# A change to a kernel

A Trainium2 kernel in Tile for eight cores. Each change is traced through the code before it is run; then its result is given, and at the end why.

## The inputs

From the reference program:

~~~python
kernel_name = 'mk_conv_preact_d2_conv_nhwc256_f8c1e7'
~~~

The reference program's inputs, by name, type and shape, before any split over the cores:

~~~text
x: bfloat16 [1, 128, 256, 256]
L0_conv_ln_w: bfloat16 [128, 256, 256]
L0_conv_ln_b: bfloat16 [128, 256, 256]
L0_conv_wq: bfloat16 [256, 128]
L0_conv_wk: bfloat16 [256, 128]
L0_conv_wv: bfloat16 [256, 128]
L0_conv_wb: bfloat16 [4, 128]
L0_conv_wg_w: bfloat16 [256, 128]
L0_conv_wg_b: bfloat16 [256]
L0_conv_wrep_w: bfloat16 [128, 256]
L0_conv_wrep_b: bfloat16 [128]
L1_conv_nonbatched_bias: bfloat16 [1, 8, 256, 256]
L1_conv_Wq: bfloat16 [256, 256]
L1_conv_Wk: bfloat16 [256, 256]
L1_conv_Wv: bfloat16 [256, 256]
L1_conv_Wg: bfloat16 [256, 256]
L1_conv_gating_bias: bfloat16 [256]
L1_conv_Wo: bfloat16 [256, 256]
L1_conv_bo: bfloat16 [256]
~~~

## The kernel

This version passes the check below. Parts that the changes do not touch are left out, as marked.

~~~python
import concourse.bass as bass
import concourse.tile as tile
from concourse import mybir
from concourse.libnrt import ArmIdentity
from concourse.masks import make_identity
from concourse.kernels.custom_comms.mesh import (
    tile_mesh_allgather_device,
    tile_mesh_alltoall_device,
)
from concourse.kernels.custom_comms.operand import get_peer_info
dt = mybir.dt
ACT = mybir.ActivationFunctionType
ALU = mybir.AluOpType
AX = mybir.AxisListType
NB_MAX = 48.0
BIAS_MAX = 30.0
REC_MAX = 1e18
REC_MIN = 1e-33
BF, FH, F32, FR = dt.bfloat16, dt.float16, dt.float32, dt.float32r
GROUPS = [list(range(8))]
CORE3 = ("core_a", "core_b", "hbm")
ROWS = 32
CH = 16
def input_shard_spec():
    return {
        "x": (None, None, CORE3, None),
        "L0_conv_ln_w": (None, CORE3, None),
        "L0_conv_ln_b": (None, CORE3, None),
    }
def kernel(tc, ins, outs):
    nc = tc.nc
    out = outs[0]
    PE, DVE, SC, POOL = nc.tensor, nc.vector, nc.scalar, nc.gpsimd
    stage = nc.dram_tensor("gather_stage", [8, CH, 256, 256], BF)
    with tc.sbuf_pool(name="const", bufs=1) as cp:
        id_b = cp.tile([128, 128], BF, name="id_b")
        id_h = cp.tile([128, 128], FH, name="id_h")
        ones_b = cp.tile([128, 128], BF, name="ones_b")
        ones_n = cp.tile([128, 128], BF, name="ones_n")
# ... lines 40 to 43 left out
        shift = cp.tile([128, 1], F32, name="shift")
        DVE.memset(shift[:], -20.0)
        shift1 = cp.tile([128, 1], F32, name="shift1")
        DVE.memset(shift1[:], 20.0)
        w1 = {n: cp.tile([128, 2, 256], BF, name="w1_" + n) for n in ("q", "k", "v", "g", "o")}
        nbT = cp.tile([128, 8, 2, 256], BF, name="nbT")
        gb1 = cp.tile([128, 2], F32, name="gb1")
        bo1 = cp.tile([128, 2], F32, name="bo1")
        bn2 = cp.tile([128, 2, 8, 6], F32, name="bn2")
        recs = cp.tile([128, 2 * ROWS, 4], F32, name="recs")
        lw = cp.tile([128, ROWS, 256], BF, name="lw", tag="A")
        raw1 = cp.tile([128, 13, 2, 256], BF, name="raw1")
        gbr = cp.tile([128, 4], BF, name="gbr")
        blk = cp.tile([128, 128], F32, name="blk")
        blk3 = blk[:].rearrange("p (g e) -> p g e", e=8)
        POOL.memset(blk[:], 1.0 / 64.0)
        POOL.affine_select(out=blk3, in_=blk3, compare_op=ALU.is_ge, fill=0.0, base=0,
                           pattern=[[-8, 16], [0, 8]], channel_multiplier=1)
        POOL.affine_select(out=blk3, in_=blk3, compare_op=ALU.is_ge, fill=0.0, base=7,
                           pattern=[[8, 16], [0, 8]], channel_multiplier=-1)
        Mp = [cp.tile([128, 2, 4, 32], BF, name=f"Mp{a}") for a in range(4)]
        for m in Mp:
            POOL.memset(m[:], 0.0)
        dummy = cp.tile([128, 2], F32, name="dummy")
        rmax = cp.tile([128, 2], F32, name="rmax")
        nbmax = cp.tile([128, 9], F32, name="nbmax")
        doubts = cp.tile([128, 4], F32, name="doubts")
        flag = cp.tile([128, 1], mybir.dt.int32, name="flag")
        ones_f = cp.tile([128, 128], F32, name="ones_f")
# ... lines 73 to 77 left out
        ):
            def bank(shape, dtype=F32, name="m"):
                return ps.tile(shape, dtype, name=name, tag="m", bufs=4)
            def pair_bank(shape, name="S"):
                return ps.tile(shape, F32, name=name, tag="S", bufs=2)
            x = lp.tile([128, ROWS, 256], BF, name="x")
            lb = lp.tile([128, ROWS, 256], BF, name="lb", tag="B")
            with tc.manual_schedule(engines={mybir.EngineType.SP}):
# ... lines 86 to 90 left out
                wqT = lp.tile([128, 256], FH, name="wqT")
                wkT = lp.tile([128, 256], FH, name="wkT")
                wgT = lp.tile([128, 256], FH, name="wgT")
                wvT = lp.tile([128, 256], FH, name="wvT")
                wbT = lp.tile([128, 4], FH, name="wbT")
                wrT = lp.tile([128, 2, 128], BF, name="wrT")
# ... lines 97 to 100 left out
                raw["wr"] = lp.tile([128, 256], BF, name="raw_wr")
                gb0 = lp.tile([128, 2], BF, name="gb0")
                gb0h = lp.tile([128, 2], F32, name="gb0h")
                rb0 = lp.tile([128, 128], BF, name="rb0")
                acc = [bank([128, 512], name=f"acc{a}") for a in range(2)]
                for t in range(16):
                    sq = wp.tile([128, 512], BF, name="sq", bufs=3)
# ... lines 108 to 114 left out
                st = lp.tile([128, 64], F32, name="st")
# ... lines 116 to 122 left out
                stall = lp.tile([128, 8, 64], F32, name="stall", tag="ga")
                tile_mesh_allgather_device(tc, stall[:], st[:], "R p f -> S p R f", replica_groups=GROUPS)
                DVE.tensor_copy(lb[:, 16:24, :8], stall[:, :, :8])
                raw["wb"] = lp.tile([4, 128], BF, name="raw_wb")
# ... lines 127 to 129 left out
                for n in ("wv", "wg_w", "wq", "wk"):
                    raw[n] = lp.tile([128, 2, 128], BF, name="raw_" + n)
# ... lines 132 to 143 left out
            tot = lp.tile([128, 64], F32, name="tot")
            DVE.tensor_reduce(tot[:], stall[:].rearrange("p r f -> p f r"), AX.X, ALU.add)
            mean, ex2 = tot[:, :32], tot[:, 32:]
            var = lp.tile([128, 32], F32, name="var")
            u = lp.tile([128, 32], F32, name="u")
            ratio = lp.tile([128, 32], F32, name="ratio")
            lnv = lp.tile([128, 1], F32, name="lnv")
            ma = lp.tile([128, 32], F32, name="ma")
# ... lines 152 to 155 left out
            DVE.tensor_tensor(ratio[:], ratio[:], var[:], ALU.mult)
            DVE.tensor_reduce(lnv[:], ratio[:], AX.X, ALU.add)
            DVE.tensor_scalar(lnv[:], lnv[:], 1.0 / 32.0, 1e-5, ALU.mult, ALU.add)
            SC.activation(u[:], u[:], ACT.Sqrt, scale=lnv[:])
            SC.activation(dummy[:], u[:, :2], ACT.Exp, scale=0.0)
            sd, u = u, lp.tile([128, 32], F32, name="u2")
            DVE.reciprocal(u[:], sd[:])
            DVE.scalar_tensor_tensor(ma[:], mean, -1.0, u[:], ALU.mult, ALU.mult)
            xl = lp.tile([128, ROWS * 256], FH, name="xl")
            xl3 = xl[:].rearrange("p (r j) -> p r j", j=256)
            vx = lp.tile([128, ROWS, 2, 4, 65], FH, name="vx")
            POOL.memset(vx[:, :, :, :, 64:65], 2.0)
            bloc = lp.tile([128, 2, 4, ROWS], FH, name="bloc")
            pbias = [bank([128, ROWS, 4], name="pbias") for _ in range(2)]
            wrp = lp.tile([128, 4, 64], BF, name="wrp")
            def centre(g):
                js = slice(8 * g, 8 * g + 8)
                if 6 <= g < 22:
                    SC.activation(
                        xl3[:, :, js], x[:, :, js], ACT.Identity, bias=ma[:, g : g + 1], scale=u[:, g : g + 1]
                    )
                else:
                    DVE.tensor_scalar(
                        xl3[:, :, js], x[:, :, js], mean[:, g : g + 1], u[:, g : g + 1], ALU.subtract, ALU.mult
                    )
            def affine(k, op, halves=((0, ROWS),)):
                w, o = ((lw, ALU.mult), (lb, ALU.add))[op]
                js = slice(64 * k, 64 * k + 64)
                for r0, r1 in halves:
                    eng = POOL if k == 3 else DVE
                    eng.tensor_tensor(xl3[:, r0:r1, js], xl3[:, r0:r1, js], w[:, r0:r1, js], o)
                if op == 0:
                    for t in range(4):
                        wb = bank([128, 512], name="warm1")
                        PE.matmul(wb[:], id_h[:], xl3[:, 8 * t : 8 * t + 8, js], start=True, stop=True)
            def weights():
                for n, dst, sc in (("wq", wqT, 0.125), ("wk", wkT, 1.0), ("wv", wvT, 1.0), ("wg_w", wgT, 1.0)):
                    pt = bank([128, 256], BF)
                    for t in range(2):
                        PE.transpose(pt[:, t * 128 : t * 128 + 128], raw[n][:, t], id_b[:])
                    SC.activation(dst[:], pt[:], ACT.Copy, scale=sc)
            def weights_out():
                DVE.tensor_scalar(gb0h[:], gb0[:], 0.5, None, ALU.mult)
                DVE.tensor_copy(wrp[:], raw["wr"][:].rearrange("o (c h) -> o h c", h=4))
                pt = bank([128, 2, 128], BF)
                for t in range(2):
                    PE.transpose(pt[:, t], wrp[:, 2 * t : 2 * t + 2].rearrange("o h c -> o (h c)"), id_b[:])
                DVE.tensor_copy(wrT[:], pt[:])
            def pair_bias(jt):
                for r in range(ROWS):
                    k0 = 256 * r + 128 * jt
                    PE.matmul(pbias[jt][:, r], xl[:, k0 : k0 + 128], wbT[:], start=True, stop=True)
                DVE.tensor_copy(bloc[:, jt], pbias[jt][:].rearrange("p r h -> p h r"))
            def values(r):
                if r % 4 == 0:
                    pv = pair_bank([128, 2, 2, 256], name="pv")
                    pvs = [pv[:, 0], pv[:, 1]]
                else:
                    pvs = [bank([128, 2, 256], name="pv1")[:] for q in range(2)]
                for q in range(2):
                    for jt in range(2):
                        k0 = 256 * (r + q) + 128 * jt
                        PE.matmul(pvs[q][:, jt], xl[:, k0 : k0 + 128], wvT[:], start=True, stop=True)
                if r % 4 == 0:
                    SC.copy(
                        vx[:, r : r + 2, :, :, :64].rearrange("p q t h c -> p (q t) h c"),
                        pv[:].rearrange("p q t (h c) -> p (q t) h c", h=4),
                    )
                else:
                    for q in range(2):
                        DVE.tensor_copy(vx[:, r + q, :, :, :64], pvs[q].rearrange("p t (h c) -> p t h c", h=4))
            EVERY = {
                mybir.EngineType.PE, mybir.EngineType.Activation, mybir.EngineType.DVE, mybir.EngineType.Pool,
            }
            with tc.manual_schedule(engines=EVERY):
                for g in [*range(24, 32), *range(8), *range(22, 24), *range(8, 22)]:
                    centre(g)
                affine(3, 0, ((0, 16), (16, 32)))
                affine(0, 0)
                affine(1, 0)
                affine(3, 1, ((16, 32), (0, 16)))
                affine(0, 1, ((16, 32), (0, 16)))
                affine(2, 0)
                affine(1, 1)
                affine(2, 1)
                pt = bank([128, 4], BF)
                PE.transpose(pt[:], raw["wb"][:], id_b[:4, :4])
                SC.copy(wbT[:], pt[:])
                pair_bias(0)
                weights()
                pair_bias(1)
                ball = lp.tile([128, 8, 256], FH, name="ball", tag="ga")
# ... lines 248 to 250 left out
                for r in range(0, ROWS, 2):
                    values(r)
                    if r == 8:
                        weights_out()
            def prepare(k):
                if k < 5:
                    pt = bank([128, 2, 2, 128], BF)
                    for jt in range(2):
                        for t in range(2):
                            PE.transpose(pt[:, jt, t], raw1[:, 8 + k, t, 128 * jt : 128 * jt + 128], id_b[:])
                    SC.copy(w1["qkvgo"[k]][:], pt[:].rearrange("p j t e -> p j (t e)"))
                elif k < 13:
                    h = k - 5
                    pt = bank([128, 2, 256], BF)
                    for kt in range(2):
                        for t in range(2):
                            PE.transpose(
                                pt[:, kt, 128 * t : 128 * t + 128], raw1[:, h, t, 128 * kt : 128 * kt + 128], id_b[:]
                            )
                    if h % 4:
                        SC.activation(nbT[:, h], pt[:], ACT.Exp)
                    else:
                        SC.copy(nbT[:, h], pt[:])
            top = lp.tile([128, 2], F32, name="top")
# ... lines 275 to 280 left out
            biasT = lp.tile([128, 2, 256], FH, name="biasT")
            biasE = lp.tile([128, 4, 2, 256], BF, name="biasE")
            def expand(h):
                src = ball[:].rearrange("p R (t h r) -> p h t R r", t=2, h=4)[:, h]
                if h == 0:
                    DVE.tensor_copy(biasT[:].rearrange("p t (R r) -> p t R r", R=8), src)
                else:
                    SC.activation(biasE[:, h].rearrange("p t (R r) -> p t R r", R=8), src, ACT.Exp)
            x1 = cp.tile([128, 2, 8, 2, CH, 16], FH, name="x1", tag="A")
            N0 = 2 * ROWS
            qs, ks, gts, Ps, os_, ogs = {}, {}, {}, {}, {}, {}
            qk = lp.tile([128, 2, 2, 2, 512], FR, name="qk", tag="B")
            Xs = []
            def swap(h):
                if h == 0:
                    Xs.append(cp.tile([128, 2, 8, 2, CH, 16], FH, name="X", tag="X"))
                X = Xs[0]
                tile_mesh_alltoall_device(
                    tc,
                    X[:, h].rearrange("p s j c i -> p s (j c i)"),
                    x1[:, h].rearrange("p s j c i -> p s (j c i)"),
                    replica_groups=GROUPS,
                )
            def gate(rr, g):
                if g == 0:
                    gts[rr] = wp.tile([128, 2, 512], FH, name="gT", bufs=6)
                pg = bank([128, 512], name="pg")
                PE.matmul(
                    pg[:], wgT[:, 128 * g : 128 * g + 128], xl[:, 512 * rr : 512 * rr + 512], start=True, stop=True
                )
                SC.activation(gts[rr][:, g], pg[:], ACT.Tanh, bias=gb0h[:, g : g + 1], scale=0.5)
            def project(rr, part):
                if part == 0:
                    qs[rr] = qk[:, 0, rr % 2]
                    ks[rr] = qk[:, 1, rr % 2]
                g = part // 2
                w, dst = ((wqT, qs[rr]), (wkT, ks[rr]))[part % 2]
                pq = bank([128, 512], name="pq")
                PE.matmul(
                    pq[:], w[:, 128 * g : 128 * g + 128], xl[:, 512 * rr : 512 * rr + 512], start=True, stop=True
                )
                if part % 2:
                    SC.copy(dst[:, g], pq[:])
                else:
                    DVE.tensor_copy(dst[:, g], pq[:])
            def scores(u):
                r, g = u // 2, u % 2
                qT, kT, c0 = qs[r // 2], ks[r // 2], 256 * (r % 2)
                S = pair_bank([128, 2, 2, 256])
                if g == 0:
                    PE.matmul(S[:, 0], id_h[:], biasT[:], start=True, stop=False)
                for kt in range(2):
                    for b in range(2):
                        pp = slice(64 * b, 64 * b + 64)
                        PE.matmul(
                            S[:, b, kt],
                            kT[pp, g, c0 + 128 * kt : c0 + 128 * kt + 128],
                            qT[pp, g, c0 : c0 + 256],
                            start=b + g > 0,
                            stop=b + g > 0 or kt == 1,
                        )
                Ps[u] = wp.tile([128, 2, 2, 256], BF, name="P", bufs=4)
                SC.activation(Ps[u][:], S[:], ACT.Exp, bias=shift[:])
            def scale(u):
                POOL.tensor_tensor(Ps[u][:, 1], Ps[u][:, 1], biasE[:, 2 * (u % 2) + 1], ALU.mult)
                if u % 2 == 1:
                    DVE.tensor_tensor(Ps[u][:, 0], Ps[u][:, 0], biasE[:, 2], ALU.mult)
            def average(u):
                r, g = u // 2, u % 2
                P = Ps.pop(u)
                if g == 0:
                    os_[r] = wp.tile([128, 2, 4, 64], FH, name="o")
                O = bank([128, 2, 2, 65], name="O")
                for qt in range(2):
                    for b in range(2):
                        for kt in range(2):
                            PE.matmul(
                                O[:, qt, b],
                                P[:, b, kt, 128 * qt : 128 * qt + 128],
                                vx[:, r, kt, 2 * g + b],
                                start=kt == 0,
                                stop=kt == 1,
                            )
                rec = recs[:, u].rearrange("p (t b) -> p t b", t=2)
                DVE.reciprocal(rec, O[:, :, :, 64])
                return O
            def divide(u, O):
                r, g = u // 2, u % 2
                rec = recs[:, u].rearrange("p (t b) -> p t b", t=2)
                DVE.tensor_tensor(
                    os_[r][:, :, 2 * g : 2 * g + 2],
                    O[:, :, :, :64],
                    rec.unsqueeze(3).to_broadcast([128, 2, 2, 64]),
                    ALU.mult,
                )
            def turn(r):
                o = os_.pop(r)
                oT = bank([128, 2, 256], FH, name="oT")
                for g in range(2):
                    for qt in range(2):
                        PE.transpose(
                            oT[:, g, 128 * qt : 128 * qt + 128],
                            o[:, qt, 2 * g : 2 * g + 2].rearrange("p h c -> p (h c)"),
                            id_h[:],
                        )
                ogs[r] = wp.tile([128, 2, 256], FH, name="og")
                DVE.scalar_tensor_tensor(
                    ogs[r][:], gts[r // 2][:, :, 256 * (r % 2) : 256 * (r % 2) + 256], 1.0, oT[:], ALU.add, ALU.mult
                )
# ... lines 390 to 406 left out
            ALL = {
                mybir.EngineType.PE, mybir.EngineType.Activation, mybir.EngineType.DVE, mybir.EngineType.Pool,
            }
            with tc.manual_schedule(engines=ALL):
                for part in range(4):
                    project(0, part)
                for rr in range(2):
                    for g in range(2):
                        gate(rr, g)
# ... lines 416 to 421 left out
                for u in range(N0 + 4):
                    if u + 1 < N0:
                        scores(u + 1)
                    if 0 <= u - 1 < N0:
                        O = average(u - 1)
                    if u // 4 + 1 < ROWS // 2:
                        project(u // 4 + 1, u % 4)
                    if u % 2 == 0 and u // 4 + 2 < ROWS // 2:
                        gate(u // 4 + 2, u % 4 // 2)
                    if 0 <= u - 1 < N0:
                        divide(u - 1, O)
                    if u % 2 == 1 and 0 <= u // 2 - 1 < ROWS:
                        turn(u // 2 - 1)
                    if u % 2 == 0 and 0 <= u // 2 - 2 < ROWS:
                        finish_row(u // 2 - 2)
                        if u // 2 - 2 == 15:
# ... lines 438 to 455 left out
        ):
            def bank(shape, dtype=F32, name="m"):
                return ps.tile(shape, dtype, name=name, tag="m", bufs=4)
            mvx = lp.tile([128, 5], F32, name="mvx")
            mv = mvx[:, :4].rearrange("p (a b) -> p a b", a=2)
            DVE.tensor_reduce(mvx[:, 4:5], doubts[:, 1:4], AX.X, ALU.add)
            tmp = lp.tile([128, 2], F32, name="tmp")
# ... lines 463 to 466 left out
            mva = lp.tile([128, 8, 5], F32, name="mva")
# ... lines 468 to 471 left out
            X = Xs[0]
            for h in range(8):
                DVE.tensor_reduce(
                    nbmax[:, h : h + 1],
                    raw1[:, h].rearrange("p t k -> p (t k)"),
                    AX.X,
                    ALU.max,
                    apply_absolute_value=True,
                )
            ms = lp.tile([128, 5], F32, name="ms")
            DVE.tensor_reduce(ms[:], mva[:].rearrange("p r f -> p f r"), AX.X, ALU.add)
            pst = bank([128, 2, 2])
            PE.matmul(pst[:].rearrange("p a b -> p (a b)"), blk[:], ms[:, :4], start=True, stop=True)
            gs = lp.tile([128, 2, 2], F32, name="gs")
            DVE.tensor_copy(gs[:], pst[:])
            rj = lp.tile([128, 2], F32, name="rj")
# ... lines 488 to 493 left out
            SC.activation(rj[:], rj[:], ACT.Sqrt)
            SC.activation(dummy[:], rj[:], ACT.Exp, scale=0.0)
            sd, rj = rj, lp.tile([128, 2], F32, name="rj2")
            DVE.reciprocal(rj[:], sd[:])
            pf = bank([128, 1], name="pf")
            DVE.tensor_reduce(nbmax[:, 8:9], nbmax[:, :8], AX.X, ALU.max)
            DVE.tensor_scalar(doubts[:, 0:1], nbmax[:, 8:9], NB_MAX, None, ALU.is_gt)
            DVE.tensor_tensor(doubts[:, 0:1], doubts[:, 0:1], ms[:, 4:5], ALU.add)
            PE.matmul(pf[:], ones_f[:], doubts[:, 0:1], start=True, stop=True)
            DVE.tensor_scalar(flag[:], pf[:], 0.0, None, ALU.is_gt)
            V = lp.tile([128, CH, 2, 8, 33], FH, name="V")
            POOL.memset(V[:, :, :, :, 32:33], 2.0)
            xn = lp.tile([128, 2, CH, 256], FH, name="xn")
            def normalise(c0, c1):
                for jt in range(2):
                    for h in range(2):
                        DVE.tensor_scalar(
                            xn[:, jt, c0:c1].rearrange("p c (s h i) -> p h s c i", s=8, h=2)[:, h],
                            X[:, h, :, jt, c0:c1],
                            gs[:, jt, 0:1],
                            rj[:, jt : jt + 1],
                            ALU.subtract,
                            ALU.mult,
                        )
            widen = lp.tile([128, 2, 128], FH, name="widen")
            offset = lp.tile([128, 2, 128], F32, name="offset")
            row = lp.tile([128, 256], F32, name="row")
            def residual():
                for jt in range(2):
                    POOL.tensor_scalar(widen[:, jt], id_h[:], sd[:, jt : jt + 1], None, ALU.mult)
                    POOL.tensor_scalar(
                        offset[:, jt], ones_f[:], gs[:, jt, 0:1], bo1[:, jt : jt + 1], ALU.mult, ALU.add
                    )
                    POOL.tensor_tensor(ident[:, jt], ones_f[:], id_h[:], ALU.mult)
            def residual_row():
                pr = bank([128, 256], name="pr")
                for jt in range(2):
                    PE.matmul(
                        pr[:, 128 * jt : 128 * jt + 128], offset[:, jt], ident[:, jt], start=True, stop=True
                    )
                SC.copy(row[:], pr[:])
            ident = lp.tile([128, 2, 128], F32, name="ident")
            with tc.collective(replica_groups=GROUPS, shared_outs=[stage[:]], sems=8, alternate_barrier_sems=True) as cc:
# ... lines 537 to 539 left out
                def arms():
                    for arm in tc.SwitchCoreId([mybir.EngineType.Pool], n=128):
                        rank = arm.logical % 8
                        yield arm, rank, arm.logical - rank
# ... lines 544 to 575 left out
                def where(n):
                    return n // 4, (n // 2) % 2, n % 2
                def project(c2, part):
                    if part == 0:
                        qs[c2] = wp.tile([128, 2, 2, 256], FH, name="qT1", bufs=3)
                        ks[c2] = wp.tile([128, 2, 2, 256], FH, name="kT1", bufs=3)
                        gs_[c2] = wp.tile([128, 2, 2, 256], FH, name="gT1", bufs=3)
                    if part < 6:
                        n, dst = (("q", qs[c2]), ("k", ks[c2]), ("g", gs_[c2]))[part // 2]
                        e = part % 2
                        pq = bank([128, 512], name="pq")
                        for jt in range(2):
                            PE.matmul(
                                pq[:],
                                w1[n][:, jt, 128 * e : 128 * e + 128],
                                xn[:, jt, 2 * c2 : 2 * c2 + 2].rearrange("p c i -> p (c i)"),
                                start=jt == 0,
                                stop=jt == 1,
                            )
                        d = dst[:, e].rearrange("p c i -> p (c i)")
                        if n == "q":
                            SC.activation(d, pq[:], ACT.Copy, scale=32.0**-0.5)
                        elif n == "k":
                            SC.copy(d, pq[:])
                        else:
                            SC.activation(d, pq[:], ACT.Tanh, bias=gb1[:, e : e + 1], scale=0.5)
                    else:
                        c = 2 * c2 + part - 6
                        pv = bank([128, 2, 256], name="pv")
                        for it in range(2):
                            for jt in range(2):
                                PE.matmul(
                                    pv[:, it],
                                    xn[:, jt, c, 128 * it : 128 * it + 128],
                                    w1["v"][:, jt],
                                    start=jt == 0,
                                    stop=jt == 1,
                                )
                        SC.copy(V[:, c, :, :, :32], pv[:].rearrange("p t (h d) -> p t h d", h=8))
                def scores(n1, n2):
# ... lines 616 to 618 left out
                    if two:
                        c, g, hp = where(n2)
                        for b in range(2):
                            S2[b] = ps.tile([128, 2, 256], F32, name="S2", tag="S2", bufs=2)
# ... lines 623 to 635 left out
                    if one:
                        for b in range(2):
                            S1[b] = ps.tile([128, 2, 256], F32, name="S1", tag="S1", bufs=2)
# ... lines 639 to 663 left out
                    if two:
                        P = Ps[n2] = wp.tile([128, 2, 2, 256], BF, name="P1", bufs=5)
# ... lines 666 to 671 left out
                    if one:
                        c, g, hp = where(n1)
                        m = Mp[(n1 // 2) % 4]
                        for b in range(2):
                            DVE.tensor_reduce(m[:, :, 2 * hp + b, 0], S1[b][:], AX.X, ALU.max, negate=True)
                def scale(n):
                    c, g, hp = where(n)
                    if hp:
                        POOL.tensor_tensor(Ps[n][:, 0], Ps[n][:, 0], nbT[:, 4 * g + 2], ALU.mult)
                def turn_max(G):
                    MT = bank([128, 256], BF, name="MT")
                    m = Mp[G % 4]
                    for qt in range(2):
                        PE.transpose(
                            MT[:, 128 * qt : 128 * qt + 128], m[:, qt].rearrange("p h e -> p (h e)"), id_b[:]
                        )
                    Mss[G] = wp.tile([128, 256], BF, name="Ms")
                    SC.copy(Mss[G][:], MT[:])
                def average(n):
                    c, g, hp = where(n)
                    P = Ps.pop(n)
                    if g == 0 and hp == 0:
                        os_[c] = wp.tile([128, 2, 256], FH, name="o1")
                    if hp == 0:
                        Os[n // 2] = bank([128, 2, 4, 33], name="O")
                    O = Os[n // 2]
                    for qt in range(2):
                        for b in range(2):
                            for kt in range(2):
                                PE.matmul(
                                    O[:, qt, 2 * hp + b],
                                    P[:, b, kt, 128 * qt : 128 * qt + 128],
                                    V[:, c, kt, 4 * g + 2 * hp + b],
                                    start=kt == 0,
                                    stop=kt == 1,
                                )
                    if hp == 1:
                        rec = wp.tile([128, 2, 4], F32, name="rec1")
                        DVE.reciprocal(rec[:], O[:, :, :, 32])
                        recs1[n // 2] = rec
                def divide(n):
                    c, g, hp = where(n)
                    if hp == 1:
                        O, rec = Os.pop(n // 2), recs1.pop(n // 2)
                        DVE.tensor_tensor(
                            os_[c][:, :, 128 * g : 128 * g + 128].rearrange("p t (h d) -> p t h d", h=4),
                            O[:, :, :, :32],
                            rec[:].unsqueeze(3).to_broadcast([128, 2, 4, 32]),
                            ALU.mult,
                        )
                def turn(c):
                    o = os_.pop(c)
                    oT = bank([128, 2, 256], FH, name="oT")
                    for g in range(2):
                        for qt in range(2):
                            PE.transpose(
                                oT[:, g, 128 * qt : 128 * qt + 128], o[:, qt, 128 * g : 128 * g + 128], id_h[:]
                            )
                    ogs[c] = wp.tile([128, 2, 256], FH, name="og1")
                    DVE.scalar_tensor_tensor(ogs[c][:], gs_[c // 2][:, :, c % 2], 1.0, oT[:], ALU.add, ALU.mult)
                def finish_channel(c):
                    og = ogs.pop(c)
                    ot = wp.tile([128, 2, 256], BF, name="ot", bufs=3)
# ... lines 735 to 752 left out
                with tc.manual_schedule(engines=ALL):
# ... lines 754 to 758 left out
                    for n in range(-4, N1 + 4):
# ... lines 760 to 771 left out
                        c = n // 4 - 1
# ... lines 773 to 788 left out
def exact(tc, ins, out):
    nc = tc.nc
    PE, DVE, SC, POOL = nc.tensor, nc.vector, nc.scalar, nc.gpsimd
    stage = nc.dram_tensor("gather_exact", [8, 8, 128, 1024], BF)
    with tc.sbuf_pool(name="x_const", bufs=1) as cp:
        id_b = cp.tile([128, 128], BF, name="id_b")
        id_h = cp.tile([128, 128], FH, name="id_h")
        ones_b = cp.tile([128, 128], BF, name="ones_b")
# ... lines 797 to 799 left out
        w1 = {n: cp.tile([128, 2, 256], BF, name="w1_" + n) for n in ("q", "k", "v", "g", "o")}
        Mp = [cp.tile([128, 2, 4, 32], BF, name=f"Mp{a}") for a in range(4)]
        for m in Mp:
            POOL.memset(m[:], 0.0)
        gb1 = cp.tile([128, 2], F32, name="gb1")
        bo1 = cp.tile([128, 256], BF, name="bo1")
        x1 = cp.tile([128, 8, 2, CH, ROWS], FH, name="x1")
        bn2 = cp.tile([128, 2, 8, 6], F32, name="bn2")
# ... lines 808 to 811 left out
        ):
            def bank(shape, dtype=F32, name="m"):
                return ps.tile(shape, dtype, name=name, tag="m", bufs=4)
            def pair_bank(shape, name="S"):
                return ps.tile(shape, F32, name=name, tag="S", bufs=2)
            x = lp.tile([128, ROWS, 256], BF, name="x")
            for t in range(4):
                nc.sync.dma_start(x[:, 8 * t : 8 * t + 8], ins["x"][0, :, 8 * t : 8 * t + 8])
            wqT = lp.tile([128, 256], FR, name="wqT")
            wkT = lp.tile([128, 256], FR, name="wkT")
            wgT = lp.tile([128, 256], FR, name="wgT")
            wvT = lp.tile([128, 256], FR, name="wvT")
            wbT = lp.tile([128, 4], FR, name="wbT")
            wrT = lp.tile([128, 2, 128], BF, name="wrT")
            raw = {}
            for n in ("wq", "wk", "wv", "wg_w"):
                raw[n] = lp.tile([128, 2, 128], BF, name="raw_" + n)
                nc.scalar.dma_start(raw[n][:], ins["L0_conv_" + n][:].rearrange("(t p) c -> p t c", p=128))
            raw["wb"] = lp.tile([4, 128], BF, name="raw_wb")
            nc.scalar.dma_start(raw["wb"][:], ins["L0_conv_wb"][:, :])
            raw["wr"] = lp.tile([128, 256], BF, name="raw_wr")
            nc.scalar.dma_start(raw["wr"][:], ins["L0_conv_wrep_w"][:, :])
            gb0 = lp.tile([128, 2], BF, name="gb0")
            nc.scalar.dma_start(gb0[:], ins["L0_conv_wg_b"][:].rearrange("(t p) -> p t", p=128))
            gb0h = lp.tile([128, 2], F32, name="gb0h")
            DVE.tensor_scalar(gb0h[:], gb0[:], 0.5, None, ALU.mult)
            rb0 = lp.tile([128, 128], BF, name="rb0")
# ... lines 839 to 848 left out
            wrp = lp.tile([128, 4, 64], BF, name="wrp")
# ... lines 850 to 854 left out
            for t in range(16):
                sq = wp.tile([128, 512], BF, name="sq")
# ... lines 857 to 860 left out
            st = lp.tile([128, 64], F32, name="st")
# ... lines 862 to 868 left out
            stall = lp.tile([128, 8, 64], F32, name="stall", tag="ga")
            tile_mesh_allgather_device(tc, stall[:], st[:], "R p f -> S p R f", replica_groups=GROUPS)
            tot = lp.tile([128, 64], F32, name="tot")
# ... lines 872 to 874 left out
            var = lp.tile([128, 32], F32, name="var")
            u = lp.tile([128, 32], F32, name="u")
            ratio = lp.tile([128, 32], F32, name="ratio")
            lnv = lp.tile([128, 1], F32, name="lnv")
# ... lines 879 to 887 left out
            mj = lp.tile([128, 256], F32, name="mj")
            aj = lp.tile([128, 256], F32, name="aj")
# ... lines 890 to 893 left out
            xl = lp.tile([128, ROWS * 256], FR, name="xl")
            vx = lp.tile([128, 64, 4, 65], FH, name="vx")
            gT = lp.tile([128, 2, ROWS * 256], FH, name="gT")
            POOL.memset(vx[:, :, :, 64:65], 1.0)
            pb = pair_bank([128, 64, 4], name="pb")
            for t in range(8):
                r = slice(4 * t, 4 * t + 4)
                lw = wp.tile([128, 4, 256], BF, name="lw")
                lb = wp.tile([128, 4, 256], BF, name="lb")
                nc.sync.dma_start(lw[:], ins["L0_conv_ln_w"][:, r])
                nc.sync.dma_start(lb[:], ins["L0_conv_ln_b"][:, r])
                t1 = wp.tile([128, 4, 256], F32, name="t1")
# ... lines 906 to 929 left out
            bloc = lp.tile([128, 2, 4, ROWS], FH, name="bloc")
# ... lines 931 to 933 left out
            ball = lp.tile([128, 8, 256], FH, name="ball", tag="ga")
# ... lines 935 to 937 left out
            biasT = lp.tile([128, 4, 2, 256], FH, name="biasT")
# ... lines 939 to 943 left out
            biasN = lp.tile([128, 4, 2, 256], FH, name="biasN")
# ... lines 945 to 952 left out
            for rr in range(ROWS // 2):
                qT = wp.tile([128, 2, 512], FR, name="qT")
                kT = wp.tile([128, 2, 512], FR, name="kT")
# ... lines 956 to 961 left out
                for r2 in range(2):
                    r = 2 * rr + r2
                    o = wp.tile([128, 2, 4, 64], FH, name="o")
                    m = Mp[r % 4]
                    for h in range(4):
                        pp = slice(64 * (h % 2), 64 * (h % 2) + 64)
                        S = bank([128, 2, 256], name="S1")
# ... lines 969 to 978 left out
                    MT = bank([128, 256], BF, name="MT")
# ... lines 980 to 983 left out
                    Ms = wp.tile([128, 256], BF, name="Ms0")
                    SC.copy(Ms[:], MT[:])
                    for g in range(2):
                        S = pair_bank([128, 2, 2, 256])
# ... lines 988 to 1011 left out
                        P = wp.tile([128, 2, 2, 256], BF, name="P", bufs=3)
                        SC.activation(P[:], S[:], ACT.Exp)
                        O = bank([128, 2, 2, 65])
# ... lines 1015 to 1024 left out
                        den = wp.tile([128, 2, 2], F32, name="den")
                        rec = wp.tile([128, 2, 2], F32, name="rec")
# ... lines 1027 to 1042 left out
                    og = wp.tile([128, 2, 256], FH, name="og")
# ... lines 1044 to 1065 left out
        ):
            def bank(shape, dtype=F32, name="m"):
                return ps.tile(shape, dtype, name=name, tag="m", bufs=4)
            def pair_bank(shape, name="S"):
                return ps.tile(shape, F32, name=name, tag="S", bufs=2)
            nbT = lp.tile([128, 8, 2, 256], BF, name="nbT")
            nbN = lp.tile([128, 8, 2, 256], BF, name="nbN")
            for n, key in (("q", "Wq"), ("k", "Wk"), ("v", "Wv"), ("g", "Wg"), ("o", "Wo")):
                rw = wp.tile([128, 2, 256], BF, name="rw")
# ... lines 1075 to 1090 left out
            gbr = lp.tile([128, 2], BF, name="gbr")
# ... lines 1092 to 1094 left out
            blk = lp.tile([128, 128], F32, name="blk")
# ... lines 1096 to 1101 left out
            mv = lp.tile([128, 2, 2], F32, name="mv")
            tmp = lp.tile([128, 2], F32, name="tmp")
# ... lines 1104 to 1107 left out
            mva = lp.tile([128, 8, 4], F32, name="mva")
# ... lines 1109 to 1111 left out
            X = lp.tile([128, 8, 2, CH, ROWS], FH, name="X")
# ... lines 1113 to 1118 left out
            ms = lp.tile([128, 4], F32, name="ms")
# ... lines 1120 to 1122 left out
            gs = lp.tile([128, 2, 2], F32, name="gs")
            DVE.tensor_copy(gs[:], pst[:])
            rj = lp.tile([128, 2], F32, name="rj")
# ... lines 1126 to 1130 left out
            xn = lp.tile([128, 2, CH, 256], FH, name="xn")
# ... lines 1132 to 1141 left out
            Xr = lp.tile([128, 2, CH, 256], FH, name="Xr")
# ... lines 1143 to 1145 left out
            V = lp.tile([128, CH, 2, 8, 33], FH, name="V")
            POOL.memset(V[:, :, :, :, 32:33], 1.0)
            with tc.collective(replica_groups=GROUPS, shared_outs=[stage[:]], sems=8, alternate_barrier_sems=True) as cc:
# ... lines 1149 to 1183 left out
                for c2 in range(CH // 2):
                    qT = wp.tile([128, 2, 2, 256], FH, name="qT1")
                    kT = wp.tile([128, 2, 2, 256], FH, name="kT1")
                    gT1 = wp.tile([128, 2, 2, 256], FH, name="gT1")
# ... lines 1188 to 1205 left out
                    ot = wp.tile([128, 2, 2, 256], BF, name="ot")
                    for cc2 in range(2):
# ... lines 1208 to 1219 left out
                        o = wp.tile([128, 2, 256], FH, name="o1")
                        for g in range(2):
                            m = Mp[(2 * c + g) % 4]
                            for hp in range(2):
                                S = pair_bank([128, 2, 2, 256])
# ... lines 1225 to 1244 left out
                            MT = bank([128, 256], BF, name="MT")
# ... lines 1246 to 1251 left out
                            Ms = wp.tile([128, 256], BF, name="Ms")
                            SC.copy(Ms[:], MT[:])
                            O = bank([128, 2, 4, 33], name="O")
                            for hp in range(2):
                                S = pair_bank([128, 2, 2, 256])
# ... lines 1257 to 1277 left out
                                P = wp.tile([128, 2, 2, 256], BF, name="P1", bufs=3)
# ... lines 1279 to 1289 left out
                            den = wp.tile([128, 2, 4], F32, name="den1")
                            rec = wp.tile([128, 2, 4], F32, name="rec1")
# ... lines 1292 to 1305 left out
                        og = wp.tile([128, 2, 256], FH, name="og1")
# ... lines 1307 to 1326 left out
~~~

## The check

Each version is built for the chip and then run in the instruction-level simulator with its race detector on. The run must end, and the outputs must be finite and agree with the reference within bounds. A version can fail by a data race, a semaphore race, a deadlock, NaN or inf, wrong values, a read of memory that it has not written, or a refusal by the build. The simulator fills memory that was never written with NaN and refuses most reads of bytes that still belong to an earlier tile. Tile gives a tile its slot at its first write; tiles of one tag take their slots in the order in which the code first writes them, while other ready work may be reordered; a deadlock over slots is found when the kernel is built. The race detector takes semaphore waits and drains, with what follows from them, as order. Queue order serves between TensorE's matmuls and transposes, except in the row-tile case below; on another engine it does not order a compute instruction's write after an earlier compute instruction's read, whatever the distance. It also counts as data races, when nothing orders them, two engines on one PSUM bank and 32-partition quadrant, reads included; two matmuls from different row tiles of one tiling mode into one bank and quadrant; and two Pool instructions in which different Q7 cores both read or both write the same 16 partitions, the cores being counted from each operand's start partition. A wait on an engine's compute instruction covers its earlier compute instructions. Most reads of SBUF or PSUM bytes last written under another tensor's name are refused, padding included.

## Change 1, to the kernel above

~~~diff
--- before.py
+++ after.py
@@ -157,37 +157,42 @@
             DVE.tensor_reduce(lnv[:], ratio[:], AX.X, ALU.add)
             DVE.tensor_scalar(lnv[:], lnv[:], 1.0 / 32.0, 1e-5, ALU.mult, ALU.add)
             SC.activation(u[:], u[:], ACT.Sqrt, scale=lnv[:])
-            SC.activation(dummy[:], u[:, :2], ACT.Exp, scale=0.0)
             sd, u = u, lp.tile([128, 32], F32, name="u2")
             DVE.reciprocal(u[:], sd[:])
             DVE.scalar_tensor_tensor(ma[:], mean, -1.0, u[:], ALU.mult, ALU.mult)
             xl = lp.tile([128, ROWS * 256], FH, name="xl")
             xl3 = xl[:].rearrange("p (r j) -> p r j", j=256)
-            vx = lp.tile([128, ROWS, 2, 4, 65], FH, name="vx")
-            POOL.memset(vx[:, :, :, :, 64:65], 2.0)
+            tn = lp.tile([128, ROWS, 256], F32, name="tn", tag="V0")
             bloc = lp.tile([128, 2, 4, ROWS], FH, name="bloc")
             pbias = [bank([128, ROWS, 4], name="pbias") for _ in range(2)]
             wrp = lp.tile([128, 4, 64], BF, name="wrp")
             def centre(g):
                 js = slice(8 * g, 8 * g + 8)
-                if 6 <= g < 22:
+                if g < 16:
                     SC.activation(
-                        xl3[:, :, js], x[:, :, js], ACT.Identity, bias=ma[:, g : g + 1], scale=u[:, g : g + 1]
+                        tn[:, :, js], x[:, :, js], ACT.Identity, bias=ma[:, g : g + 1], scale=u[:, g : g + 1]
                     )
                 else:
                     DVE.tensor_scalar(
-                        xl3[:, :, js], x[:, :, js], mean[:, g : g + 1], u[:, g : g + 1], ALU.subtract, ALU.mult
+                        tn[:, :, js], x[:, :, js], mean[:, g : g + 1], u[:, g : g + 1], ALU.subtract, ALU.mult
                     )
-            def affine(k, op, halves=((0, ROWS),)):
-                w, o = ((lw, ALU.mult), (lb, ALU.add))[op]
-                js = slice(64 * k, 64 * k + 64)
-                for r0, r1 in halves:
-                    eng = POOL if k == 3 else DVE
-                    eng.tensor_tensor(xl3[:, r0:r1, js], xl3[:, r0:r1, js], w[:, r0:r1, js], o)
-                if op == 0:
-                    for t in range(4):
-                        wb = bank([128, 512], name="warm1")
-                        PE.matmul(wb[:], id_h[:], xl3[:, 8 * t : 8 * t + 8, js], start=True, stop=True)
+            def affine(j0, j1, op):
+                js = slice(j0, j1)
+                if j0 >= 160:
+                    if op == 0:
+                        POOL.tensor_tensor(tn[:, :, js], tn[:, :, js], lw[:, :, js], ALU.mult)
+                    else:
+                        for rs in (slice(16, 32), slice(0, 16)):
+                            POOL.tensor_tensor(xl3[:, rs, js], tn[:, rs, js], lb[:, rs, js], ALU.add)
+                elif op == 0:
+                    DVE.tensor_tensor(xl3[:, :, js], tn[:, :, js], lw[:, :, js], ALU.mult)
+                else:
+                    for rs in (slice(16, 32), slice(0, 16)):
+                        DVE.tensor_tensor(xl3[:, rs, js], xl3[:, rs, js], lb[:, rs, js], ALU.add)
+            def warm_up(j0):
+                for t in range(4):
+                    wb = bank([128, 512], name="warm1")
+                    PE.matmul(wb[:], id_h[:], xl3[:, 8 * t : 8 * t + 8, j0 : j0 + 64], start=True, stop=True)
             def weights():
                 for n, dst, sc in (("wq", wqT, 0.125), ("wk", wkT, 1.0), ("wv", wvT, 1.0), ("wg_w", wgT, 1.0)):
                     pt = bank([128, 256], BF)
@@ -206,52 +211,55 @@
                     k0 = 256 * r + 128 * jt
                     PE.matmul(pbias[jt][:, r], xl[:, k0 : k0 + 128], wbT[:], start=True, stop=True)
                 DVE.tensor_copy(bloc[:, jt], pbias[jt][:].rearrange("p r h -> p h r"))
-            def values(r):
-                if r % 4 == 0:
-                    pv = pair_bank([128, 2, 2, 256], name="pv")
-                    pvs = [pv[:, 0], pv[:, 1]]
+            def values(r, how):
+                n = 2 if how == "two" else 1
+                if n == 2:
+                    pv = pair_bank([128, 2, 2, 256], name="pv")[:]
                 else:
-                    pvs = [bank([128, 2, 256], name="pv1")[:] for q in range(2)]
-                for q in range(2):
+                    pv = bank([128, 1, 2, 256], name="pv1")[:]
+                for q in range(n):
                     for jt in range(2):
                         k0 = 256 * (r + q) + 128 * jt
-                        PE.matmul(pvs[q][:, jt], xl[:, k0 : k0 + 128], wvT[:], start=True, stop=True)
-                if r % 4 == 0:
-                    SC.copy(
-                        vx[:, r : r + 2, :, :, :64].rearrange("p q t h c -> p (q t) h c"),
-                        pv[:].rearrange("p q t (h c) -> p (q t) h c", h=4),
-                    )
+                        PE.matmul(pv[:, q, jt], xl[:, k0 : k0 + 128], wvT[:], start=True, stop=True)
+                dst = vx[:, r : r + n, :, :, :64].rearrange("p q t h c -> p (q t) h c")
+                src = pv.rearrange("p q t (h c) -> p (q t) h c", h=4)
+                if how == "dve":
+                    DVE.tensor_copy(dst, src)
                 else:
-                    for q in range(2):
-                        DVE.tensor_copy(vx[:, r + q, :, :, :64], pvs[q].rearrange("p t (h c) -> p t h c", h=4))
+                    SC.copy(dst, src)
             EVERY = {
                 mybir.EngineType.PE, mybir.EngineType.Activation, mybir.EngineType.DVE, mybir.EngineType.Pool,
             }
             with tc.manual_schedule(engines=EVERY):
-                for g in [*range(24, 32), *range(8), *range(22, 24), *range(8, 22)]:
+                for g in range(26):
+                    centre(g + 20 if g < 6 else g - 6)
+                for g in range(26, 32):
                     centre(g)
-                affine(3, 0, ((0, 16), (16, 32)))
-                affine(0, 0)
-                affine(1, 0)
-                affine(3, 1, ((16, 32), (0, 16)))
-                affine(0, 1, ((16, 32), (0, 16)))
-                affine(2, 0)
-                affine(1, 1)
-                affine(2, 1)
+                affine(160, 208, 0)
+                affine(208, 256, 0)
+                affine(0, 64, 0)
+                affine(160, 208, 1)
+                affine(0, 64, 1)
+                affine(208, 256, 1)
+                affine(64, 128, 0)
+                warm_up(0)
+                affine(128, 160, 0)
+                affine(64, 128, 1)
+                affine(128, 160, 1)
+                SC.activation(dummy[:], u[:, :2], ACT.Exp, scale=0.0)
                 pt = bank([128, 4], BF)
                 PE.transpose(pt[:], raw["wb"][:], id_b[:4, :4])
                 SC.copy(wbT[:], pt[:])
+                weights()
+                warm_up(0)
                 pair_bias(0)
-                weights()
                 pair_bias(1)
+                vx = lp.tile([128, ROWS, 2, 4, 65], FH, name="vx", tag="V0")
+                POOL.memset(vx[:, :, :, :, 64:65], 2.0)
                 ball = lp.tile([128, 8, 256], FH, name="ball", tag="ga")
                 tile_mesh_allgather_device(
                     tc, ball[:], bloc[:].rearrange("p t h r -> p (t h r)"), "R p f -> S p R f", replica_groups=GROUPS
                 )
-                for r in range(0, ROWS, 2):
-                    values(r)
-                    if r == 8:
-                        weights_out()
             def prepare(k):
                 if k < 5:
                     pt = bank([128, 2, 2, 128], BF)
@@ -408,11 +416,22 @@
                 mybir.EngineType.PE, mybir.EngineType.Activation, mybir.EngineType.DVE, mybir.EngineType.Pool,
             }
             with tc.manual_schedule(engines=ALL):
+                values(0, "two")
                 for part in range(4):
                     project(0, part)
-                for rr in range(2):
-                    for g in range(2):
-                        gate(rr, g)
+                for r in (2, 3):
+                    values(r, "dve")
+                values(4, "two")
+                weights_out()
+                for r in (6, 7):
+                    values(r, "dve")
+                for g in range(2):
+                    gate(0, g)
+                values(8, "two")
+                for r in (10, 11):
+                    values(r, "dve")
+                for g in range(2):
+                    gate(1, g)
                 expand(0)
                 scores(0)
                 expand(1)
@@ -430,6 +449,9 @@
                         gate(u // 4 + 2, u % 4 // 2)
                     if 0 <= u - 1 < N0:
                         divide(u - 1, O)
+                    if 12 + 2 * u < ROWS:
+                        values(12 + 2 * u, "act")
+                        values(13 + 2 * u, "dve")
                     if u % 2 == 1 and 0 <= u // 2 - 1 < ROWS:
                         turn(u // 2 - 1)
                     if u % 2 == 0 and 0 <= u // 2 - 2 < ROWS:
@@ -470,14 +492,6 @@
             )
             swap(1)
             X = Xs[0]
-            for h in range(8):
-                DVE.tensor_reduce(
-                    nbmax[:, h : h + 1],
-                    raw1[:, h].rearrange("p t k -> p (t k)"),
-                    AX.X,
-                    ALU.max,
-                    apply_absolute_value=True,
-                )
             ms = lp.tile([128, 5], F32, name="ms")
             DVE.tensor_reduce(ms[:], mva[:].rearrange("p r f -> p f r"), AX.X, ALU.add)
             pst = bank([128, 2, 2])
@@ -495,12 +509,6 @@
             SC.activation(dummy[:], rj[:], ACT.Exp, scale=0.0)
             sd, rj = rj, lp.tile([128, 2], F32, name="rj2")
             DVE.reciprocal(rj[:], sd[:])
-            pf = bank([128, 1], name="pf")
-            DVE.tensor_reduce(nbmax[:, 8:9], nbmax[:, :8], AX.X, ALU.max)
-            DVE.tensor_scalar(doubts[:, 0:1], nbmax[:, 8:9], NB_MAX, None, ALU.is_gt)
-            DVE.tensor_tensor(doubts[:, 0:1], doubts[:, 0:1], ms[:, 4:5], ALU.add)
-            PE.matmul(pf[:], ones_f[:], doubts[:, 0:1], start=True, stop=True)
-            DVE.tensor_scalar(flag[:], pf[:], 0.0, None, ALU.is_gt)
             V = lp.tile([128, CH, 2, 8, 33], FH, name="V")
             POOL.memset(V[:, :, :, :, 32:33], 2.0)
             xn = lp.tile([128, 2, CH, 256], FH, name="xn")
@@ -537,6 +545,22 @@
                 pas = {a.logical: a.pa for a in (ArmIdentity(k, n=128) for k in range(128))}
                 blocks = [(0, 3)] + [(c, c + 2) for c in range(3, 15, 2)] + [(15, 16)]
                 block_of = {c: b for b, (lo, hi) in enumerate(blocks) for c in range(lo, hi)}
+                def check(h):
+                    if h < 8:
+                        DVE.tensor_reduce(
+                            nbmax[:, h : h + 1],
+                            raw1[:, h].rearrange("p t k -> p (t k)"),
+                            AX.X,
+                            ALU.max,
+                            apply_absolute_value=True,
+                        )
+                        return
+                    pf = bank([128, 1], name="pf")
+                    DVE.tensor_reduce(nbmax[:, 8:9], nbmax[:, :8], AX.X, ALU.max)
+                    DVE.tensor_scalar(doubts[:, 0:1], nbmax[:, 8:9], NB_MAX, None, ALU.is_gt)
+                    DVE.tensor_tensor(doubts[:, 0:1], doubts[:, 0:1], ms[:, 4:5], ALU.add)
+                    PE.matmul(pf[:], ones_f[:], doubts[:, 0:1], start=True, stop=True)
+                    DVE.tensor_scalar(flag[:], pf[:], 0.0, None, ALU.is_gt)
                 def arms():
                     for arm in tc.SwitchCoreId([mybir.EngineType.Pool], n=128):
                         rank = arm.logical % 8
@@ -577,8 +601,8 @@
                     return n // 4, (n // 2) % 2, n % 2
                 def project(c2, part):
                     if part == 0:
-                        qs[c2] = wp.tile([128, 2, 2, 256], FH, name="qT1", bufs=3)
-                        ks[c2] = wp.tile([128, 2, 2, 256], FH, name="kT1", bufs=3)
+                        qs[c2] = wp.tile([128, 2, 2, 256], FR, name="qT1", bufs=3)
+                        ks[c2] = wp.tile([128, 2, 2, 256], FR, name="kT1", bufs=3)
                         gs_[c2] = wp.tile([128, 2, 2, 256], FH, name="gT1", bufs=3)
                     if part < 6:
                         n, dst = (("q", qs[c2]), ("k", ks[c2]), ("g", gs_[c2]))[part // 2]
@@ -769,6 +793,8 @@
                             residual_row()
                         if n == 2:
                             normalise(8, 16)
+                        if n % 4 == 2 and 0 <= n // 4 - 2 < 9:
+                            check(n // 4 - 2)
                         c = n // 4 - 1
                         if 0 <= n - 1 < N1:
                             average(n - 1)
~~~

### Trace

1. The hunks in order.
 - Hunk 1: the dummy Exp moves later. `tn` [128,32,256] F32 appears under tag V0. `centre` writes `tn`; `affine` is recut by column ranges; `warm_up` is split out.
 - Hunk 2: `values` takes a mode (one or two rows; tags S or m). The centre and affine order changes, `weights()` precedes `pair_bias(0)`, and `vx` moves under tag V0 after `pair_bias(1)`.
 - Hunk 3: `values` and `weights_out` enter the second schedule, before and between `gate`s.
 - Hunk 4: `values(12 + 2*u)` and `values(13 + 2*u)` go inside the u loop.
 - Hunks 5 to 7: the `nbmax` reduces and the `pf`/`flag` chain move into `check(h)`.
 - Hunks 8 and 9: `qT1` and `kT1` become FR; `check` is called where `n % 4 == 2`.

2. Does `centre` fill all of `tn`? The first loop gives groups 20..25 for g=0..5 and 0..19 for g=6..25; the second gives 26..31. That is all 32 groups, so columns 0..255. The affine ranges 160–208, 208–256, 0–64, 64–128 and 128–160 also cover 256 without overlap. Each range gets op 0 before op 1. Below 160, op 0 writes `xl3` and op 1 adds in place; from 160 up, op 0 rewrites `tn` and op 1 writes `xl3`, both row halves. No element of `xl` is left unwritten.

3. Operand legality of the new work. Pool takes F32 `tn` and BF `lw` in SBUF, never PSUM. All operands start at partition 0, so core k meets only its own 16 partitions. ACT Identity takes [128,1] bias and scale from `ma` and `u`, as before, with an F32 SBUF output. Legal.

4. Does `u` still mean the reciprocal inside `centre`? `sd, u = u, lp.tile(... "u2")` precedes the calls, and `for u in range(N0 + 4)` rebinds it only afterwards. The moved dummy Exp reads `u2`, which is written and finite, at scale 0.0. Its result is not used in the printed lines.

5. Slot V0. `tn` is 32·256·4 = 32768 bytes; `vx` is 32·2·4·65·2 = 33280. The slot takes the larger, which `vx` already needed, so this part does not grow. First writes come in code order: `tn` in `centre`, then `vx` by `POOL.memset(vx[:, :, :, :, 64:65], 2.0)`. The last readers of `tn` are Pool `affine(208, 256, 1)` and DVE `affine(128, 160, 0)`, both earlier in code.
 Could the memset strike while they read? The release of `tn` depends on all its accessors, and the first write to `vx` depends on that release. Own-engine order alone would not do on Pool, but the accessor record includes Pool's own reads. DVE's last `tn` read does not wait for anything behind the memset, so there is no cycle.

6. Is every `vx` row written under its own name before `average`? Before the loop: 0,1 (two), 2, 3, 4,5 (two), 6, 7, 8,9 (two), 10, 11. In the loop u=0 gives 12 and 13; u=9 gives 30 and 31; u=10 gives 32, which is refused by `< ROWS`. `average(u - 1)` reads row (u-1)//2: row 0 at u=1, row 12 at u=25, row 31 at u=63. Each row is at least 12 loop trips ahead or before the loop. Channel 64 comes from the memset and channels :64 from the copies, so all 65 columns read by the matmul are `vx` bytes.

7. Shapes in `values`. With n=2, `pv` is [128,2,2,256] F32, 4 KiB, two banks of tag S. With n=1 it is 2 KiB, one bank of tag m. In `vx` the row step is 520 elements and the t step is 260, so `(q t)` merges evenly. Each matmul writes 256 columns with start=True and no accumulation.

8. Slots of tag m with 4 buffers in the u loop. In trips 0 to 9 the PE order is O (from u=1), pq, possibly pg, pv1 (act), pv1 (dve), possibly oT or y. Can O pin a slot that pv1 needs? `divide(u - 1, O)` is written before `values`, and DVE reaches it after reciprocal and, on even trips, the pq copy, both fed by earlier PE work. At u=1: O, pq, pv1, pv1; all consumers stand before the next request. No cycle forms. Tag S at the start: pv(0), pv(4), pv(8), then scores(0); each is evacuated by ACT before anything that waits on a later one.

9. Tag m in the first schedule: four warm1 tiles, the wb transpose, four weight transposes, four warm1 again, pbias0, pbias1. `pbias` is created early but takes its slot at the first matmul, in this order. At most two stay live.

10. Moved readers of weights. `gate` reads `gb0h`, which only `weights_out` writes. It is called after `values(4, "two")`, ahead of `gate(0, g)`. `wrT` is written there too, before any `finish_row`. `project(0, ..)` and `values` read weights written by `weights()` in the earlier schedule. `qk` under tag B follows `lb`, whose readers are all in the affines. Ordered.

11. `check`. The calls fall at n=10, 14, …, 38 for h=0..7, and at n=42 for the final step, provided the loop reaches it; CH·4 = 64 items would. The nine columns of `nbmax` are written before `nbmax[:, :8]` is reduced. `raw1` sits in `cp`, and `ms` and `doubts` are still alive. At n=42 `pf` needs an m slot while one O is open (opened by `average(40)`, closed by `divide(41)`); other m tiles shown are consumed at once. PE waits on DVE for `doubts`, and DVE's earlier instructions need only earlier PE work.
 Could `flag` be read before n=42? Its reader is not in the printed lines; the verdict cannot rest on it. It would naturally choose `exact` after the loop.

12. FR for `qT1` and `kT1`. Each tile grows from 2 KiB to 4 KiB, three buffers, two tags: +12 KiB. Printed second-phase sizes: const near 64 KiB (A 16, X 16, raw1 13, nbT 8, w1 5, rest small), V 16.5, xn 16, small tiles near 4, and wp near 24+6+10+3 plus small ones. That is about 150 KiB, well short of 208.
 Both operands of the q·k product become FR together, and ACT writes them through `SC.activation` and `SC.copy`. Phase one already multiplies FR slices with start/stop beside an FH bias matmul. The phase-two score lines are partly left out; FR on 32-row slices is not stated as barred, and the Trainium skill's PSUM page only notes that float32r forces the column group. Row tiles by partition slice are unaffected by dtype; b goes to separate S tiles, each its own bank.

13. Values: keeping the normalised data in F32 until the affine, and q and k in FR, lowers rounding error. The 2.0 column still pairs with `ADD 1.0` gating. Nothing shifts a scale.

14. Weighing. No fault follows from the printed lines. The riskiest new access is the Pool memset of `vx` over `tn` bytes, closed by the tag V0 release that depends on every `tn` accessor. Remaining doubt lies in FR inside the unseen score lines and in where `flag` is read. The forecast is a pass.

Verdict before the run: it passes the check (chance of passing: 75 in 100).

### Result

The version passed the check.

## Why change 1 passed

A near version read memory that it had not written, or went out of bounds:

~~~text
concourse.bass_interp.WorkerFailure: Worker process crashed during simulation: 1 (exit code 1), 2 (exit code 1), 3 (exit code 1), 4 (exit code 1), 5 (exit code 1), 6 (exit code 1), 7 (exit code 1), 8 (exit code 1)
Worker 1 raised RuntimeError: Attempt to read data for sbuf tensor gb0h_209 (id: 46) accessed memory that's uninitialized
(The other workers' errors are in this exception's `raised`, and on stderr.)
~~~

From that version to this one:

~~~diff
--- before.py
+++ after.py
@@ -423,4 +423,5 @@
                     values(r, "dve")
                 values(4, "two")
+                weights_out()
                 for r in (6, 7):
                     values(r, "dve")
@@ -432,5 +433,4 @@
                 for g in range(2):
                     gate(1, g)
-                weights_out()
                 expand(0)
                 scores(0)
~~~

The near version broke at the bias of the early gates. `gate` reads `gb0h` in `SC.activation(gts[rr][:, g], pg[:], ACT.Tanh, bias=gb0h[:, g : g + 1], scale=0.5)`, and in this path the only printed write is `DVE.tensor_scalar(gb0h[:], gb0[:], 0.5, None, ALU.mult)` inside `weights_out()`.

The change moves that call out of the first schedule, where the former kernel ran it at `if r == 8:`, ahead of every gate. Here it follows `values(4, "two")`, so both that write and the copy into `wrT` still precede `gate(0, g)`.

The near version called `weights_out()` after `gate(1, g)`. Four gates, `gate(0, 0)` to `gate(1, 1)`, were then issued before any write of `gb0h`. Its message names exactly that: `sbuf tensor gb0h_209` was read while `uninitialized`. The two versions differ only in the place of that one call.

The rule comes from the message and the stated check: for most reads, bytes must be written, in code order, before they are read. Dependency tracking cannot make a read wait for a write that the code issues later.

The other moved buffer also holds. `vx` takes the V0 slot after the readers of `tn`, and its rows 0 to 11 are filled before the loop and 12 to 31 in trips 0 to 9.

The trace in hindsight. The forecast was right. Step 10 decided it: it names `weights_out` as the only writer of `gb0h` and places it ahead of `gate(0, g)`, the very line whose move broke the near version.

Step 11 is false in one count: "The nine columns of `nbmax` are written before `nbmax[:, :8]` is reduced". `check(0)` to `check(7)` write eight columns; the ninth, `nbmax[:, 8:9]`, is the output of that reduce. The order still holds.

Step 11 on the reader of `flag` and step 12 on the FR score operands rested on left-out lines. The pass settles both for the check; no run on a chip is shown.

To carry over. When a change moves a helper that prepares several operands to a later place, list every tile it writes and find the first reader of each. Here `weights_out()` feeds `wrT` and also the gate's bias `gb0h`, which is needed sooner.
